# A change to a kernel

A Trainium2 kernel in Tile. Each change is traced through the code before it is run; then its result is given, and at the end why.

## The inputs

From the reference program:

~~~python
kernel_name = 'mk_gnn_preln_d1_gnn_r8_06bf6d'
_drawn_inputs = setup_inputs
def setup_inputs(seed: int=0):
    np.random.seed(seed)
    _w = jnp.asarray
    def _rec_inputs():
        import jax
        import jax.numpy as jnp
        _gk = jax.random.key(seed)
        x = -0.0003713 + 1 * jax.random.normal(jax.random.fold_in(_gk, 1), (12500, 256), jnp.float32)
        _s = jax.random.randint(jax.random.fold_in(_gk, 2), (100000,), 0, 12500, jnp.int32)
        _d = jax.random.randint(jax.random.fold_in(_gk, 3), (100000,), 0, 12500, jnp.int32)
        _loop = jnp.arange(12500, dtype=jnp.int32)
        src = jnp.concatenate([_s, _d, _loop])
        dst = jnp.concatenate([_d, _s, _loop])
        _o = jnp.argsort(dst, stable=True)
        src = src[_o]
        dst = dst[_o]
        edge_type_8 = jax.random.randint(jax.random.fold_in(_gk, 12), (212500,), 0, 8, jnp.int32)
        return (x, src, dst, edge_type_8)
    x, src, dst, edge_type_8 = _rec_inputs()
    def _L0_gnn_setup():
        import jax, jax.numpy as jnp
        import numpy as np
        N_NODES = 6250
        N_EDGES = 100000
        IN_FEAT = 256
        OUT_FEAT = 256
        NUM_RELS = 8
        ALPHA = 0.5
        key = jax.random.key(seed)
        k1, k2, k3, k4, k5, k6 = jax.random.split(key, 6)
        x = jax.random.normal(k1, (N_NODES, IN_FEAT), dtype=jnp.float32)
        edge_index = jax.random.randint(k2, (2, N_EDGES), 0, N_NODES, dtype=jnp.int64)
        edge_type = jax.random.randint(k3, (N_EDGES,), 0, NUM_RELS, dtype=jnp.int64)
        gain = float(np.sqrt(2.0))
        lim_w = gain * float(np.sqrt(6.0 / (IN_FEAT + OUT_FEAT)))
        weight = jax.random.uniform(k4, (NUM_RELS, IN_FEAT, OUT_FEAT), dtype=jnp.float32, minval=-lim_w, maxval=lim_w)
        loop_weight = jax.random.uniform(k5, (IN_FEAT, OUT_FEAT), dtype=jnp.float32, minval=-lim_w, maxval=lim_w)
        h_bias = jnp.zeros((OUT_FEAT,), dtype=jnp.float32)
        return {'edge_index': edge_index, 'x': x, 'edge_type': edge_type, 'weight': weight, 'h_bias': h_bias, 'loop_weight': loop_weight}
    _L0_gnn_all = _L0_gnn_setup()
    _L0_gnn_in = {k: v for k, v in _L0_gnn_all.items() if k in ('weight', 'h_bias', 'loop_weight')}
    del _L0_gnn_all
    return {'x': x, 'src': src, 'dst': dst, 'edge_type_8': edge_type_8, 'L0_gnn_weight': _L0_gnn_in['weight'], 'L0_gnn_h_bias': _L0_gnn_in['h_bias'], 'L0_gnn_loop_weight': _L0_gnn_in['loop_weight']}
def setup_inputs(seed=0):
    import zlib
    import numpy as np
    out = dict(_drawn_inputs(seed))
    spreads = {'L0_gnn_h_bias': (0.0, 0.31)}
    factors = {}
    for name, (base, spread) in spreads.items():
        noise = np.random.default_rng([zlib.crc32(name.encode()), seed]).standard_normal(out[name].shape)
        drawn = base * np.exp(spread * noise) if base else spread * noise
        out[name] = jnp.asarray(drawn.astype(out[name].dtype))
    for name, factor in factors.items():
        out[name] = (out[name] * factor).astype(out[name].dtype)
    return out
~~~

## The kernel

This version passes the check below. Parts that the changes do not touch are left out, as marked.

~~~python
import dataclasses
from contextlib import ExitStack
import concourse.bass as bass
import concourse.tile as tile
from concourse import mybir
from concourse.masks import make_identity, make_lower_triangular
from concourse._compat import with_exitstack
F32 = mybir.dt.float32
BF16 = mybir.dt.bfloat16
U8 = mybir.dt.uint8
I32 = mybir.dt.int32
AF = mybir.ActivationFunctionType
ALU = mybir.AluOpType
AX = mybir.AxisListType
PSUM = bass.MemoryType.PSUM
DRAM = bass.MemoryType.DRAM
SYNC_DEP = mybir.DependencyInfo(mybir.DependencyClass.Sync, mybir.DependencyReason.DATA)
DVE = mybir.EngineType.DVE
SP = mybir.EngineType.SP
ACT = mybir.EngineType.Activation
P = 128
EPS = 1e-5
ALPHA = 0.5
XG = 4
EDGES = 271
TURN = 16
RAW = 112
SPAN = TURN * EDGES
BEFORE = 6
WIDE = 312
SHIFT = 6
LASTS = 22
PLACES = 32
TURNS = 256
NEAR = 8
WIN = 22
REACH = ((0, 13), (0, 22))
GROUP = 128
SLOTS = 6
CLEARED = 3
RING = GROUP * SLOTS
MSGS = 66
AHEAD = 64
STARTED = 24
STEEP = 2
NARROW = 170
SLOPE = 5
NEXT = 24
CLOSE = 8
SINGLE = 28
FETCH = 4
SOURCES = 32
BY_SP = (0, 2)
HOLD = 8
FAR = 36
COUNTERS = 4
QUAD = 4
LEAD = 4
PAIR = 2
LAG = 1
BANKS = 4
DELAY = 6
# ... lines 63 to 68 stand in the diff
PREP = 232
LOADED = 20
EARLY = 44
SETTLE = 4
ROOM = 5
SHARE = 1.15
OVERDUE = 24
REGS = 16
class Plan:
    def __init__(self, N, E):
        U = PAIR * P
        first = RAW * U
        self.NU = NU = -(-E // U) if E <= first else RAW + -(-(E - first) // EDGES)
        self.EU = E - (NU - 1) * U if E <= first else E - first - (NU - RAW - 1) * EDGES
        self.NB = NB = 1 + -(-max(0, NU - RAW) // P)
        self.NT = NU * PAIR - (1 if self.EU <= P else 0)
        self.rate = N / E * EDGES
        s = 6.5 * (E / 4) ** 0.5 + EDGES
        lines = [(U, 0), (EDGES, first - RAW * EDGES)]
        last = (1.05 * EDGES, 1.05 * (first - RAW * EDGES) - 0.05 * E - 0.8 * EDGES + s)
        self.low = [(a * N / E, (b - s) * N / E) for a, b in [*lines, last]]
        self.high = [(a * N / E, (b + s) * N / E) for a, b in lines]
        self.starts = list(range(0, N, GROUP))
        self.ends = self.starts[1:] + [N]
        self.NG = len(self.starts)
        self.last = [
            min([NU - 1, *(int((e + 2 - b) / a) + 1 for a, b in self.low)]) for e in self.ends]
        self.last[-1] = NU - 1
        self.first = [
            max(0, min(int((s - WIN - 2 - b) / a) for a, b in self.high) - 1) if s else 0
            for s in self.starts]
        self.blocks = [
            [k for k in range(1, NB)
             if max(a * (RAW + P * (k - 1)) + b for a, b in self.low) <= e + NEAR
             and max(a * min(NU - 1, RAW + P * k - 1) + b for a, b in self.high) + WIN + LASTS + 2 >= s]
            for s, e in zip(self.starts[::XG], self.starts[XG::XG] + [N])]
        self.typed = min([q for q, b in enumerate(self.blocks) if b], default=len(self.blocks))
        assert XG * self.typed >= SLOTS
def general_path(tc, x, src, dst, etype, bias, out, h32, w, wl, ident):
    nc = tc.nc
    N, D = x.shape
    E = src.shape[0]
    KC = D // P
    R = w.shape[2] // D
    with tc.tile_pool(name="gd", bufs=1, space=DRAM) as gd, \
            tc.tile_pool(name="gc", bufs=1) as gc, \
            tc.tile_pool(name="gs", bufs=1) as gs, \
            tc.tile_pool(name="gp", bufs=1, space=PSUM) as gp:
        hx = gd.tile([N * R, D], F32, name="hx")
        acc = gd.tile([N + P, D], F32, name="gacc")
        before = gc.tile([P, P], F32, name="before")
        make_lower_triangular(nc, before, val=1.0, diag=False)
        spare = gc.tile([P, 1], F32, name="spare")
        nc.gpsimd.iota(spare, pattern=[[0, 1]], base=N, channel_multiplier=1,
                       allow_small_or_imprecise_dtypes=True)
        bias_bc = gc.tile([P, D], F32, name="bias_bc")
        nc.sync.dma_start(
            bias_bc, bass.AP(tensor=bias.tensor, offset=bias.offset, ap=[[0, P], [1, D]]))
        def at(a, start, n):
            return a[start : start + n] if isinstance(start, int) else a[bass.ds(start, n)]
        def nodes(d0, n):
            hr = gs.tile([P, D], F32, name="g_hr")
            nc.sync.dma_start(hr[:n], at(h32, d0, n))
            xr = gs.tile([P, D], F32, name="g_xr")
# ... lines 133 to 138 left out
            ph = gp.tile([P, D], F32, name="g_ph")
# ... lines 140 to 144 left out
            hs = gs.tile([P, R, D], F32, name="g_hs")
            for r in range(R):
                pr = gp.tile([P, D], F32, name="g_pr")
                for c in range(KC):
                    nc.tensor.matmul(
                        pr[:n], ht[:, c, :n], w[:, c, r * D : (r + 1) * D],
# ... lines 151 to 154 left out
        def edges(e0, n):
# ... lines 156 to 162 left out
            row = gs.tile([P, P], I32, name="g_row")
            nc.sync.dma_start(row[:n, :n], at(dst, e0, n).unsqueeze(0).to_broadcast([n, n]))
            same = gs.tile([P, P], F32, name="g_same")
            nc.vector.tensor_copy(same[:n, :n], row[:n, :n])
# ... lines 167 to 178 left out
                of[:n], c["s"][:n], float(R), c["t"][:n], op0=ALU.mult, op1=ALU.add)
            m = gs.tile([P, D], F32, name="g_m")
            nc.gpsimd.indirect_dma_start(
                out=m[:n], out_offset=None, in_=hx[:, :],
                in_offset=bass.IndirectOffsetOnAxis(ap=of[:n, 0:1], axis=0))
            ps = gp.tile([P, D], F32, name="g_ps")
            nc.tensor.matmul(ps[:n], same[:n, :n], m[:n], start=True, stop=True)
            ss = gs.tile([P, D], F32, name="g_ss")
            nc.vector.tensor_copy(ss[:n], ps[:n])
            nc.gpsimd.indirect_dma_start(
                out=acc[:, :], out_offset=bass.IndirectOffsetOnAxis(ap=to[:n, 0:1], axis=0),
                in_=ss[:n], in_offset=None, compute_op=ALU.add)
        for body, total in ((nodes, N), (edges, E)):
            if total // P:
                with tc.For_i(0, total // P * P, P) as i:
                    body(i, P)
            if total % P:
                body(total // P * P, total % P)
        nc.sync.dma_start(out, acc[:N])
@with_exitstack
def kernel_body(
    ctx: ExitStack,
    tc: tile.TileContext,
    x: bass.AP,
    src: bass.AP,
    dst: bass.AP,
    etype: bass.AP,
    weight: bass.AP,
    bias: bass.AP,
    loop_weight: bass.AP,
    out: bass.AP,
):
    nc = tc.nc
    N, D = x.shape
    E = src.shape[0]
    R = weight.shape[0]
    KC = D // P
    C = R * max(n for _, n in REACH)
    assert KC * R * WIN <= 512
    plan = Plan(N, E)
    NT = plan.NT
    U = PAIR * P
    NU = plan.NU
    EU = plan.EU
    NB = plan.NB
    TB, SB = (R - 1).bit_length(), SHIFT
    assert R == 1 << TB and N << (TB + SB) < 1 << 24
    assert RAW <= P and RAW % REGS == 0 and WIDE - U < 1 << SB and SPAN < N and P % TURN == 0 and BEFORE + EDGES < WIDE
    scale = ALPHA**0.5
    loop_scale = (1.0 - ALPHA) ** 0.5
    dram = ctx.enter_context(tc.tile_pool(name="dram", bufs=1, space=DRAM))
    h32 = dram.tile([N, D], F32, name="h32")
    h32_bytes = h32.bitcast(U8).rearrange("n d -> (n d)").unsqueeze(0)
    const = ctx.enter_context(tc.tile_pool(name="const", bufs=1))
    ident = const.tile([P, P], F32, name="ident")
    eps = const.tile([P, 1], F32, name="eps")
    ones = const.tile([P, 1], F32, name="ones")
    w = const.tile([P, KC, R * D], F32, name="w")
    wl = const.tile([P, KC, D], F32, name="wl")
    low = const.tile([P, NB], F32, name="low")
    high = const.tile([P, NB], F32, name="high")
    counts = const.tile([P, NB], F32, name="counts")
# ... lines 241 to 246 stand in the diff
    flag = const.tile([1, 1], I32, name="flag")
    NK = -(-N // RING)
    wraps = const.tile([P, NK], F32, name="wraps")
    def row_of(u):
        return (0, u) if u < RAW else (1 + (u - RAW) // P, (u - RAW) % P)
    def place_of(t):
        u, i = divmod(t, PAIR)
        half = 0 if PAIR * u + 1 == NT else PAIR - 1 - i
        b, row = row_of(u)
        return b, half, row
    with ExitStack() as main:
        ring = main.enter_context(tc.tile_pool(name="ringp", bufs=1))
        acc = ring.tile([P, KC, R, RING + 2 * WIN], F32, name="acc")
        ep = main.enter_context(tc.tile_pool(name="ep", bufs=1))
        rowp = main.enter_context(tc.tile_pool(name="rowp", bufs=ROWS))
        idx = main.enter_context(tc.tile_pool(name="idx", bufs=2))
        cols = main.enter_context(tc.tile_pool(name="cols", bufs=2))
        small = main.enter_context(tc.tile_pool(name="small", bufs=4))
        msgs = main.enter_context(tc.tile_pool(name="msgs", bufs=MSGS // PAIR))
        ohs = main.enter_context(tc.tile_pool(name="ohs", bufs=2 + LEAD // QUAD))
        early = main.enter_context(tc.tile_pool(name="early", bufs=1))
        marks = main.enter_context(tc.tile_pool(name="marks", bufs=1))
        selves = main.enter_context(tc.tile_pool(name="selves", bufs=SLOTS + 1))
        types = main.enter_context(tc.tile_pool(name="types", bufs=2))
        ps_e = main.enter_context(tc.tile_pool(name="ps_e", bufs=1, space=PSUM))
        banks = [ps_e.tile([P, 512], F32, name=f"ps{i}") for i in range(BANKS)]
        ps_c = main.enter_context(tc.tile_pool(name="ps_c", bufs=1, space=PSUM))
        fixed = ps_c.tile([P, 512], F32, name="fixed")
        iota_f = fixed[:, :C]
        packed = fixed[:, C : C + WIDE].bitcast(I32)
        assert C + WIDE <= 512
        ps_d = main.enter_context(tc.tile_pool(name="ps_d", bufs=1, space=PSUM))
        pt = ps_d.tile([P, 512], F32, name="pt")
        ps_o = main.enter_context(tc.tile_pool(name="ps_o", bufs=1, space=PSUM))
        outs = [ps_o.tile([P, 2, D], F32, name=f"po{i}") for i in range(2)]
        msg, oh, offsets, kind = {}, {}, {}, {}
        firsts, stops, loops, marked, typed, gidx, col = {}, {}, {}, {}, {}, {}, {}
        added, zeroed = {}, {}
        single, fetches = {}, {SP: [], ACT: []}
        counters = [tc.alloc_semaphore(f"rows{i}") for i in range(COUNTERS)]
        fetched, summed = {}, {}
        state = {"h32": None}
        runs = {}
        def in_run(kind, i, last):
            name, count = runs.get(kind, (None, 0))
            key = f"{kind}{count}"
            if last:
                if name is not None:
                    tc.declare_fence(i.ins, group=key)
                runs[kind] = (None, count + 1)
            else:
                tc.no_tile_sem_insts.add(i.ins.name)
                tc.add_to_no_dep_group(key, i.ins)
                runs[kind] = (key, count)
            return i
        def load_indices(b):
            nat = {name: ep.tile([P, WIDE + 1], I32, name=f"nat_{name}") for name in "std"}
            if b == 0:
                for name, a in (("s", src), ("d", dst), ("t", etype)):
                    nc.sync.dma_start(nat[name][:, :U], bass.AP(
                        tensor=a.tensor, offset=a.offset, ap=[[U, P], [1, U]]))
                return nat
            rows_ = min(P, NU - RAW - (b - 1) * P)
            first = RAW * U + (b - 1) * P * EDGES
            begins = [first + r * EDGES - BEFORE for r in range(rows_)]
            full = sum(e + WIDE + 1 <= E for e in begins)
            spans = [first + k * SPAN for k in range(-(-rows_ // TURN))]
            nat["spans"] = small.tile([P, 2], I32, name="spans")
# ... lines 315 to 319 left out
            for name, a, more in (("s", src, 0), ("d", dst, 1), ("t", etype, 0)):
# ... lines 321 to 324 left out
                for r in range(full, rows_):
# ... lines 326 to 330 left out
            for k, e in enumerate(spans):
                n = min(TURN, rows_ - k * TURN)
# ... lines 333 to 336 left out
        def turned(got, cols, to):
            def turn():
                for i in range(PAIR):
                    half = slice(i * P, (i + 1) * P)
                    in_run("turns", nc.tensor.transpose(
# ... lines 342 to 350 left out
        def kept_sources(b, got):
            def keep():
                single[b] = idx.tile([P, P], I32, name="single")
                nc.vector.tensor_single_scalar(
                    single[b], got["sf"][:, :P], float(D * 4), op=ALU.mult)
# ... lines 356 to 364 left out
        def sources(b, got):
            if b == 0:
                def copy():
                    nc.vector.tensor_copy(work_tile(got, "sf", 2)[:, :U], got["s"][:, :U])
                return [copy, *turned(
# ... lines 370 to 373 left out
            def spans():
                got["from_"] = small.tile([P, 1], F32, name="from_")
                nc.vector.tensor_tensor(got["from_"], got["spans"][:, 0:1], steps, op=ALU.add)
                got["kept"] = small.tile([P, 1], F32, name="kept")
# ... lines 378 to 382 left out
            def stays():
                nc.vector.tensor_scalar(
                    work_tile(got, "stay", 1), got["rise"], 0.0, None, op0=ALU.is_equal)
                firsts[b] = small.tile([P, 1], F32, name="firsts")
# ... lines 387 to 411 left out
        def last_edges(b, got):
# ... lines 413 to 434 left out
            def number():
                got["ends"] = small.tile([P, 1], F32, name="number")
                nc.vector.tensor_reduce(got["ends"], got["end"][:, :EDGES], AX.X, ALU.add)
                stops[b] = small.tile([P, 1], F32, name="ends")
                nc.vector.tensor_tensor(stops[b], firsts[b], got["ends"], op=ALU.add)
            def kept():
# ... lines 441 to 443 left out
                loops[b] = small.tile([P, 2, PLACES + LASTS], BF16, name="loops")
# ... lines 445 to 448 left out
            def begins():
                at = small.tile([P, LASTS], I32, name="at")
# ... lines 451 to 457 left out
        def columns(b, got):
            halves = [(slice(i * P, (i + 1) * P), o, n)
                      for i, (o, n) in enumerate(REACH if b < NB - 1 else ((0, WIN), (0, WIN)))]
            def bases():
                if b == 0:
                    got["first"] = got["d"][:, 0:1]
                else:
                    up = small.tile([P, 1], I32, name="up")
                    nc.vector.tensor_single_scalar(
                        up, got["rest"][:, 0:1], TB, op=ALU.logical_shift_right)
                    got["first"] = small.tile([P, 1], F32, name="first")
                    nc.vector.tensor_tensor(got["first"], up, got["from_"], op=ALU.add)
                got["base"] = small.tile([P, 1], F32, name="base")
                nc.vector.tensor_scalar(
                    got["base"], got["first"], low[:, b : b + 1], high[:, b : b + 1],
# ... lines 473 to 500 left out
            def offs():
                off = small.tile([P, 1], F32, name="off")
                nc.vector.tensor_tensor(off, got["from_"], got["base"], op=ALU.subtract)
                got["add"] = small.tile([P, PAIR], F32, name="add")
                for i, (_, o, _) in enumerate(halves):
# ... lines 506 to 508 left out
            def fits():
                fit = got["fit"] = small.tile([P, 1], F32, name="fit")
# ... lines 511 to 513 left out
                far = small.tile([P, 4], F32, name="far")
                nc.vector.tensor_tensor(far[:, 0:1], got["first"], got["base"], op=ALU.subtract)
# ... lines 516 to 528 left out
            def moved():
                work_tile(got, "col", 2)
                for i, (h, _, _) in enumerate(halves):
# ... lines 532 to 545 left out
            def sum_():
                got["valid"] = small.tile([P, 1], F32, name="valid")
# ... lines 548 to 559 left out
        def places(b, got):
            def wraps_():
                got["wrapped"] = small.tile([P, NK], F32, name="wrapped")
                nc.vector.tensor_scalar(
                    got["wrapped"], wraps, got["base"][:, 0:1], None, op0=ALU.is_lt)
            def turns():
                got["turns"] = small.tile([P, 1], F32, name="turns")
                nc.vector.tensor_reduce(got["turns"], got["wrapped"], AX.X, ALU.add)
            def position():
                got["pos"] = small.tile([P, 1], F32, name="pos")
# ... lines 570 to 574 left out
            def keep():
                place[b] = small.tile([1, P], I32, name="offs")
                nc.vector.tensor_copy(place[b], pt[0:1, :P])
            return [wraps_, turns, position, lambda: shared(turn, [(2, keep)], wait=SETTLE)]
        def verdict(got):
            def count():
                got["count"] = small.tile([P, 1], F32, name="count")
                nc.vector.tensor_reduce(got["count"], counts, AX.X, ALU.add)
            def total():
                nc.tensor.matmul(pt[0:1, 0:1], got["count"], ones, start=True, stop=True)
            def differs():
                nc.vector.tensor_scalar(flag, pt[0:1, 0:1], float(E), None, op0=ALU.not_equal)
            def compare():
                shared(total, [(2, differs)], wait=SETTLE)
            return [count, compare]
        place = {}
        jobs, active, writes, background = [], [], [], []
        done = {"norm": 0, "weights": False, "late": [], "tile": None, "free": 0, "step": False}
        def shared(first, then, ready=lambda: True, wait=0):
            if done["tile"] is None:
                first()
                for _, f in then:
                    f()
                return
            jobs.append((first, list(then), ready, done["tile"] + wait, done["step"]))
        def advance(t):
            if active:
                at, f, _ = active[0]
                if t is None and writes:
                    writes.pop(0)[2]()
                elif (t is None or at <= t) and not writes:
                    active.pop(0)
                    f()
                    if not active:
                        done["free"] = done["tile"] + ROOM
                return
            for k, (first, then, ready, at, of_step) in enumerate(jobs):
                if ready() and (t is None or max(at, done["free"]) <= t):
                    jobs.pop(k)
                    first()
                    active.extend((done["tile"] + d, f, of_step) for d, f in then)
                    return
        def step():
            while held():
                advance(None)
            done["step"] = True
            background.pop(0)[1]()
            done["step"] = False
        def held():
            return any(j[-1] for j in active) or any(j[-1] for j in jobs)
        def prepare(b):
            got = {}
            return [
                lambda: got.update(load_indices(b)), *sources(b, got), *last_edges(b, got),
                *columns(b, got), *places(b, got), *(verdict(got) if b == NB - 1 else [])]
        pieces = []
        for d in range(0, N, XG * P):
            k = min(XG, (N - d) // P)
            pieces += [(d, k, P)] if k else []
            if (N - d) // P < XG and (N - d) % P:
                pieces.append((d + k * P, 1, N - d - k * P))
        def rows_of(a, i):
# ... lines 637 to 653 stand in the diff
            stats, parts = bunch[0], bunch[1:]
            bunch.clear()
            rows_ = [(row, n) for r, n, _ in parts for row in r]
            k = len(rows_)
            halves = stats[:, :k, :].rearrange("p k (h c) -> p k h c", h=2)
            both = small.tile([P, 2 * BATCH, 3], F32, name="both")
            nc.vector.tensor_tensor(both[:, :k, :], halves[:, :, 0, :], halves[:, :, 1, :], op=ALU.add)
            spread = small.tile([P, 2 * BATCH], F32, name="spread")
            nc.vector.tensor_tensor(
                spread[:, :k], halves[:, :, 0, 1], halves[:, :, 1, 1], op=ALU.subtract)
            nc.vector.scalar_tensor_tensor(
                spread[:, :k], spread[:, :k], D / 4.0, spread[:, :k], op0=ALU.mult, op1=ALU.mult)
            nc.vector.tensor_tensor(spread[:, :k], spread[:, :k], both[:, :k, 2], op=ALU.add)
            rstd = small.tile([P, 2 * BATCH], F32, name="rstd")
            nc.scalar.activation(rstd[:, :k], spread[:, :k], AF.Sqrt, bias=eps, scale=1.0 / D)
            shift = small.tile([P, 2 * BATCH], F32, name="shift")
            def after():
                nc.vector.reciprocal(rstd[:, :k], rstd[:, :k])
                nc.vector.scalar_tensor_tensor(
                    shift[:, :k], both[:, :k, 1], -0.5, rstd[:, :k], op0=ALU.mult, op1=ALU.mult)
                for j, (row, n) in enumerate(rows_):
                    nc.scalar.activation(
                        row, row, AF.Relu, bias=shift[:n, j : j + 1], scale=rstd[:n, j : j + 1])
                for _, _, then in parts:
                    if then is not None:
                        then()
            return [after]
        xts = {}
        def load_rows(i):
            if i < len(pieces):
                _, k, n = pieces[i]
                xts[i] = rowp.tile([P, XG, D], F32, tag="rows", name="xt")
                nc.sync.dma_start(xts[i][:n, :k, :], rows_of(x, i))
        def norm_rows(i):
            d, k, n = pieces[i]
            xt = xts.pop(i)
            def rest():
                nc.sync.dma_start(rows_of(h32, i), xt[:n, :k, :])
                load_rows(i + ROWS - 2)
            moments([xt[:n, j, :] for j in range(k)], n, rest)
        def room(t):
            both = msgs.tile([P, PAIR, D], F32, name="msg")
            for i in range(PAIR):
                msg[t + i] = both[:, i, :]
        def single_rows(t):
            return (t % SINGLE == SINGLE - 1 and t + 2 * NEAR < NT
                    and state["h32"] is not None and t // QUAD * QUAD >= state["h32"] + LATE)
        def begin_fetch(t):
            if t not in msg:
                room(t - t % PAIR)
            fetched[t] = len(fetched)
            for k, r in enumerate(range(0, P, SOURCES)):
                engine = SP if k in BY_SP else ACT
                fetches[engine].append((
                    done["tile"] + HOLD,
                    lambda r=r, engine=engine: load_sources(t, r, engine)))
        def gather(t):
            if t % PAIR == 0 and t not in msg:
                room(t)
            if t % QUAD:
                kind[t] = kind[t - 1]
            else:
                kind[t] = "h" if state["h32"] is not None and t >= state["h32"] + LATE else "x"
            table = {"h": h32, "x": x}[kind[t]]
            b, i, u = place_of(t)
            if single_rows(t) and t not in fetched and t - done["tile"] >= FAR:
# ... lines 720 to 723 left out
            i = nc.gpsimd.indirect_dma_start(
                out=msg[t], out_offset=None, in_=table[:, :],
# ... lines 726 to 733 left out
        def load_sources(t, r0, engine):
            b, _, u = place_of(t)
            _, vals = nc.values_load_multi_w_load_instructions(
                single[b][u : u + 1, r0 : r0 + SOURCES], engines=[engine],
                min_val=0, max_val=(N - 1) * D * 4,
# ... lines 739 to 741 left out
            def fetch_row(i, v):
                j = queue.dma_start(
                    msg[t][r0 + i : r0 + i + 1, :].bitcast(U8), h32_bytes[:, bass.ds(v, D * 4)])
# ... lines 745 to 747 left out
                if i == 0 and k >= COUNTERS:
                    tc.add_manual_dep(
                        j.ins, summed[k - COUNTERS], SYNC_DEP, reason="counter is at rest")
            for i, v in reversed(list(enumerate(vals))):
                fetches[engine].insert(0, (0, lambda i=i, v=v: fetch_row(i, v)))
        def fetch(n):
            for list_ in fetches.values():
                for _ in range(n):
                    if list_ and list_[0][0] <= done["tile"]:
                        list_.pop(0)[1]()
# ... lines 758 to 773 left out
        def load_offsets(u0):
            n = min(REGS, NU - u0)
            b, q = row_of(u0)
            _, vals = nc.values_load_multi_w_load_instructions(
                place[b][0:1, q : q + n], engines=[DVE], min_val=0, max_val=RING - 1,
                skip_runtime_bounds_check_because="clamped to the ring where it is computed")
            for i, v in enumerate(vals):
                offsets[u0 + i] = v
        def edge_sums(t):
            m, o = msg.pop(t), oh.pop(t)
# ... lines 784 to 790 left out
            free = added.get(t // PAIR - BANKS)
            if i == 0 and free is not None and latest["pe"] is not None:
                tc.add_manual_dep(latest["pe"], free.name, SYNC_DEP, reason="bank is free")
            if i == 0 and latest["pe"] is not None:
# ... lines 795 to 799 left out
            for c in range(KC):
# ... lines 801 to 803 left out
                in_run("sums", j, end and c == KC - 1)
# ... lines 805 to 813 left out
        def add_sums(u, ps):
            empty = []
            for g in range(1, plan.NG):
                if plan.first[g] == u:
                    while plan.first[g] and (g, "slot") not in zeroed:
                        advance(None)
                    empty += [zeroed.pop(k) for k in [k for k in zeroed if k[0] == g]]
            a = acc[:, :, :, bass.ds(offsets.pop(u), WIN)]
# ... lines 822 to 832 left out
        def turn_nodes(g, pool):
            n = plan.ends[g] - plan.starts[g]
            pst = pt[:, : KC * P].rearrange("p (c d) -> p c d", c=KC)
            def turn():
                rows_ = got["h", g // XG][:, g % XG, :]
                for c in range(KC):
                    in_run("turns", nc.tensor.transpose(
                        pst[:, c, :n], rows_[:n, c * P : (c + 1) * P], ident[:n, :n]), c == KC - 1)
# ... lines 841 to 844 left out
        def begin(g):
# ... lines 846 to 849 left out
            def own(r):
# ... lines 851 to 854 left out
                in_run("own", i, r == R - 1)
                if r == R - 1:
                    zeroed[g, "slot"] = i.ins
            def write():
                for r in range(R):
                    writes.append((g, 0.42, lambda r=r: own(r)))
            shared(turn, [(2, write), (2, keep)], lambda: q in typed)
        def mark(q):
# ... lines 863 to 865 left out
            for k, b in enumerate(plan.blocks[q]):
                m = marks.tile([P, 2, XG * GROUP], BF16, tag=f"mark{k}", name="mark")
                for i, edge in enumerate((firsts[b], stops[b])):
                    in_run("marks", nc.vector.tensor_scalar(
                        m[:, i, :], line, edge, float(-plan.starts[XG * q]),
                        op0=ALU.subtract, op1=ALU.is_ge), b == plan.blocks[q][-1] and i == 1)
                marked[q].append((b, m))
        def find_types(q):
            def find():
                parts = [(b, m, i) for b, m in marked.pop(q) for i in range(2)]
                for b, m, i in parts:
                    in_run("types", nc.tensor.matmul(
# ... lines 878 to 891 left out
            def spread():
                nc.tensor.matmul(pt, ones_b[:LASTS], marked.pop(q), start=True, stop=True)
# ... lines 894 to 898 left out
        def load_groups(name, table, q):
# ... lines 900 to 903 left out
            rows_ = got[name, q] = rowp.tile([P, XG, D], F32, tag="rows", name=f"{name}r")
            if full:
                nc.sync.dma_start(
                    rows_[:, :full, :],
                    table[d0 : d0 + full * P].rearrange("(k p) d -> p k d", p=P))
            if rest:
                nc.sync.dma_start(rows_[:rest, full, :], table[d0 + full * P : d1])
        def group_ahead(g):
# ... lines 912 to 917 left out
            if g == 0:
                work.append((0.0, lambda: load(0)))
            if q < plan.typed:
# ... lines 921 to 923 left out
                work.append((0.4, turned_nodes))
            if k == XG - 2:
                work.append((0.0, lambda: load(q + 1)))
# ... lines 927 to 932 left out
        def group_work(g):
# ... lines 934 to 936 left out
            def product(r, c):
# ... lines 938 to 943 left out
                else:
                    lhs, rhs = acc[:, c, r, s0 : s0 + n], w[:, c, r * D : (r + 1) * D]
                i = nc.tensor.matmul(got["out", g][:n], lhs, rhs, start=(r == R and c == 0),
                                     stop=(r == R - 1 and c == KC - 1))
                latest["pe"] = in_run(
                    "loops" if r == R else "products", i, r >= R - 1 and c == KC - 1).ins
                if (r, c) == (R, 0) and g < 2:
                    tc.add_manual_dep(i.ins, done["bias"], SYNC_DEP, reason="one engine at a time")
# ... lines 952 to 954 left out
            def finish():
                q, k = divmod(g, XG)
                rows_ = got["x", q]
                nc.vector.tensor_add(rows_[:n, k, :], rows_[:n, k, :], outs[g % 2][:n, 1, :])
                nc.vector.tensor_add(rows_[:n, k, :], rows_[:n, k, :], got["out", g][:n])
                if XG * (q + 1) >= plan.NG:
                    nc.sync.dma_start(out[d0 : d0 + n], rows_[:n, k, :])
                elif k == XG - 1:
                    first = plan.starts[XG * q]
                    nc.sync.dma_start(
                        out[first : d0 + n].rearrange("(k p) d -> p k d", p=P), rows_)
# ... lines 966 to 979 left out
            def last():
                done["late"].append((done["tile"] + REST, finish))
            work = []
            for r in [R, *range(R)]:
                for c in range(KC):
                    work.append((0.55, lambda r=r, c=c: product(r, c)))
            work.append((0.0, last))
            return work
        with tc.manual_schedule():
# ... lines 989 to 995 left out
            tid = small.tile([P, NB], I32, name="tid")
# ... lines 997 to 1001 left out
            nc.vector.memset(ones, 1.0)
            nc.vector.memset(ones_b, 1.0)
            nc.vector.memset(zero, 0.0)
            head = len(sources(0, {}))
            for f in load[1 : 1 + head]:
                f()
            for t in range(min(STARTED, NT)):
                gather(t)
            gathered = min(STARTED, NT)
            for bound, lines in ((low, plan.low), (high, plan.high)):
                whole = small.tile([P, NB], I32, name="whole")
                f = small.tile([P, NB], F32, name="bound_f")
                nc.vector.tensor_scalar(f, tid, *lines[0], op0=ALU.mult, op1=ALU.add)
                for a, b in lines[1:]:
                    other = small.tile([P, NB], F32, name="bound_o")
                    nc.vector.tensor_scalar(other, tid, a, b, op0=ALU.mult, op1=ALU.add)
                    nc.vector.tensor_max(f, f, other)
                nc.vector.tensor_scalar(
                    whole, f, 0.0, float(max(0, N - WIN)), op0=ALU.max, op1=ALU.min)
                nc.vector.tensor_copy(bound, whole)
            turn = small.tile([P, 1], I32, name="turn")
            nc.vector.tensor_single_scalar(turn, tid[:, 0:1], TURN - 1, op=ALU.bitwise_and)
            for column, a, b in ((steps, EDGES - U, -BEFORE), (most, -U, SPAN)):
                nc.vector.tensor_scalar(
                    column, turn, float(a), float(b), op0=ALU.mult, op1=ALU.add)
            nc.vector.tensor_scalar(
                limit, tid[:, 0:1], float(row_of(NU - 1)[1]), float(-P if NT % PAIR else 0),
                op0=ALU.is_equal, op1=ALU.mult)
            nc.vector.tensor_scalar(limit, limit, float(U), None, op0=ALU.add)
            nc.vector.tensor_copy(line, iota_i)
            nc.vector.tensor_copy(iota_f, line[:, 1 : C + 1])
            for f in load[1 + head :]:
                f()
            nc.vector.memset(acc[:, :, :, RING:].rearrange("p c r d -> p (c r) d"), 0.0)
            for g in range(min(CLEARED, plan.NG)):
                clear(g)
            background += [(4 * (g - CLEARED), lambda g=g: clear(g))
                           for g in range(CLEARED, min(SLOTS, plan.NG))]
            def load_weights():
                bias_in = got["bias"] = rowp.tile([P, XG, D], F32, tag="rows", name="biasr")[:, 0, :]
                nc.sync.dma_start(
                    bias_in, bass.AP(tensor=bias.tensor, offset=bias.offset, ap=[[0, P], [1, D]]))
                for c in range(KC):
                    nc.sync.dma_start(
                        w[:, c, :].rearrange("p (r o) -> p r o", r=R),
                        weight[:, c * P : (c + 1) * P, :].rearrange("r p o -> p r o"))
                    nc.sync.dma_start(wl[:, c, :], loop_weight[c * P : (c + 1) * P, :])
            def scale_weights():
                for o in outs:
                    i = nc.vector.tensor_copy(o[:, 1, :], got["bias"])
                done["bias"] = i.ins.name
                for c in range(KC):
                    nc.scalar.mul(w[:, c, :], w[:, c, :], scale)
                    nc.scalar.mul(wl[:, c, :], wl[:, c, :], loop_scale)
                done["weights"] = True
            def norms_end(t):
                state["h32"] = t + AHEAD
                load_weights()
                background.append((t + 6, scale_weights))
                background.sort(key=lambda a: a[0])
            def blocks_ahead(t):
                for b in range(1, NB):
                    if t == max(0, PAIR * (RAW + P * (b - 1)) - PREP):
# ... lines 1065 to 1076 stand in the diff
            late = done["late"]
            next_group = 0
            load_offsets(0)
            after = []
            for i in range(min(FIRST, len(pieces) - 1)):
                norm_rows(i)
                if i % 2:
                    after += close()
                if len(after) > 1:
                    after.pop(0)()
            after += close()
            done["norm"] = min(FIRST, len(pieces) - 1)
            for t in range(0, 2 * BATCH, BATCH):
                after += batch(t)
                while len(after) > 1:
                    after.pop(0)()
            for t in range(0, min(NT, LEAD + 1), QUAD):
                onehots(t)
            for t in range(NT):
                done["tile"] = t
                if t + FAR >= gathered and single_rows(t + FAR):
                    begin_fetch(t + FAR)
                while gathered < min(NT, goal(t)):
                    gather(gathered)
                    gathered += 1
                fetch(FETCH)
                blocks_ahead(t)
                credit = min(0.0, credit) + SHARE - (0.52 if t % PAIR else 0.0)
                for f in after:
                    f()
                after = []
                if t % BATCH == BATCH - 1:
                    if done["norm"] < len(pieces):
# ... lines 1110 to 1115 stand in the diff
                            norm_rows(done["norm"])
                            done["norm"] += 1
                            if t % BATCH % 2 or NT <= 400 or done["norm"] == len(pieces):
                                after += close()
                    if NT <= 400:
                        for f in after:
                            f()
                        after = []
                    if done["norm"] == len(pieces):
                        for f in after:
                            f()
                        after = []
                        norms_end(t)
                if t % QUAD == 2 and t + LEAD + QUAD - 2 < NT:
                    onehots(t + LEAD + QUAD - 2)
                    credit -= 0.89
                if t % (PAIR * REGS) == 0 and t // PAIR + REGS < NU:
                    load_offsets(t // PAIR + REGS)
                ps = edge_sums(t)
                while late and late[0][0] <= t:
                    late.pop(0)[1]()
                    credit -= 0.83
                advance(t)
                while writes and credit > 0:
                    _, cost, f = writes.pop(0)
                    credit -= cost
                    f()
                if active:
                    advance(t)
                if not active:
                    advance(t)
                while (background and background[0][0] <= t and not held()
                       and (credit > 0 or background[0][0] <= t - OVERDUE)):
                    step()
                    credit -= 0.65
                budget = total = 0.0
                for _, until, c, _ in queue:
                    total += c
                    budget = max(budget, total / max(1, until - t) + 1e-9)
                while queue and (budget > 0 and t >= queue[0][0] or t >= queue[0][1]):
                    _, _, c, f = queue.pop(0)
                    budget -= c
                    f()
                if t % PAIR == PAIR - 1 or t == NT - 1:
                    waiting.append((t // PAIR, ps))
                while waiting and (len(waiting) > LAG or t == NT - 1):
                    u, ps = waiting.pop(0)
                    add_sums(u, ps)
                    while (next_group < plan.NG and plan.last[next_group] <= u
                           and (done["weights"] or (NT <= 400 and done["norm"] == len(pieces)))):
                        g = next_group
                        while background and NT <= 400:
                            step()
                        until = PAIR * (plan.first[g + SLOTS] - 3) - REST if g + SLOTS < plan.NG else NT - 1
                        ready = t + max(0, min(DELAY, NT - 1 - t - 2 * DELAY))
                        if g >= plan.NG - SOON:
                            ready = min(ready, t + 1)
                        until = max(ready, min(until, ready + int(GROUP / plan.rate * PAIR)))
                        if g >= plan.NG - SOON:
                            until = min(until, ready + DELAY)
                        if g and g % SLOTS == 0:
                            wrap(g)
                        work = [] if g else group_ahead(0)
# ... lines 1179 to 1181 left out
                        for c, f in work:
                            queue.append((ready, until, c, f))
# ... lines 1184 to 1189 left out
            while queue or late:
                if late:
                    late.pop(0)[1]()
                else:
                    queue.pop(0)[3]()
    with tc.If(state["general"]):
        general_path(tc, x, src, dst, etype, bias, out, h32, w, wl, ident)
_INS = ['x', 'src', 'dst', 'edge_type_8', 'L0_gnn_weight', 'L0_gnn_h_bias', 'L0_gnn_loop_weight']
def kernel(**inputs):
# ... lines 1199 to 1205 left out
    for name in _INS:
        a = _np.ascontiguousarray(inputs[name])
        arrays[f"in_{name}_dram"] = a
        args.append(nc.dram_tensor(f"in_{name}_dram", a.shape, _mybir.dt.from_np(a.dtype), kind="ExternalInput").ap())
    shape = tuple(inputs["x"].shape)
    args.append(nc.dram_tensor("out_0_dram", shape, _mybir.dt.float32, kind="ExternalOutput").ap())
# ... lines 1212 to 1215 left out
~~~

## The check

Each version is built for the chip and then run in the instruction-level simulator with its race detector on. The run must end, and the outputs must be finite and agree with the reference within bounds. A version can fail by a data race, a semaphore race, a deadlock, NaN or inf, wrong values, a read of memory that it has not written, or a refusal by the build. The simulator fills memory that was never written with NaN and refuses most reads of bytes that still belong to an earlier tile. Tile gives a tile its slot at its first write; tiles of one tag take their slots in the order in which the code first writes them, while other ready work may be reordered; a deadlock over slots is found when the kernel is built. The race detector takes semaphore waits and drains, with what follows from them, as order. Queue order serves between TensorE's matmuls and transposes, except in the row-tile case below; on another engine it does not order a compute instruction's write after an earlier compute instruction's read, whatever the distance. It also counts as data races, when nothing orders them, two engines on one PSUM bank and 32-partition quadrant, reads included; two matmuls from different row tiles of one tiling mode into one bank and quadrant; and two Pool instructions in which different Q7 cores both read or both write the same 16 partitions, the cores being counted from each operand's start partition. A wait on an engine's compute instruction covers its earlier compute instructions. Most reads of SBUF or PSUM bytes last written under another tensor's name are refused, padding included.

## Change 1, to the kernel above

~~~diff
--- before.py
+++ after.py
@@ -63,6 +63,7 @@
 REST = 3
 SOON = 8
 BATCH = 4
+SHARED = 3
 ROWS = 6
 FIRST = 4
 LATE = 8
@@ -241,6 +242,7 @@
     line = const.tile([P, XG * GROUP], F32, name="line")
     ones_b = const.tile([P, P], BF16, name="ones_b")
     zero = const.tile([P, 1], F32, name="zero")
+    unused = const.tile([P, D], F32, name="unused")
     steps = const.tile([P, 1], F32, name="steps")
     most = const.tile([P, 1], F32, name="most")
     limit = const.tile([P, 1], F32, name="limit")
@@ -637,17 +639,31 @@
             d, k, n = pieces[i]
             return a[d : d + k * n].rearrange("(k p) d -> p k d", p=n)
         bunch = []
-        def moments(rows_, n, then):
+        def moments(rows_, n, then, begun=None):
             if not bunch:
-                bunch.append(small.tile([P, 2 * BATCH, 6], F32, name="stats"))
+                bunch.append(small.tile([P, 2 * BATCH, 6], F32, name="stats") if begun is None else begun)
                 if n < P:
                     nc.vector.memset(bunch[0], 0.0)
             stats = bunch[0]
+            here = rows_ if begun is None else rows_[:-SHARED]
             for row in rows_:
                 k = sum(len(r) for r, _, _ in bunch[1:])
-                in_run("stats", nc.vector.bn_stats(stats[:n, k, :], row), row is rows_[-1])
+                if begun is None or len(bunch) - 1 < len(here):
+                    in_run("stats", nc.vector.bn_stats(stats[:n, k, :], row), row is here[-1])
                 bunch.append(([row], n, None))
             bunch.append(([], n, then))
+        def moments_by_scalar(stats, rows_, first):
+            n = len(rows_)
+            slots = stats[:, first : first + n, :]
+            nc.vector.memset(slots[:, :, 5], 0.0)
+            for k, row in enumerate(rows_):
+                nc.scalar.activation(
+                    unused, row, AF.Identity, scale=1.0 / D, accum_out=slots[:, k, 1:2])
+            for k, row in enumerate(rows_):
+                nc.scalar.activation(
+                    unused, row, AF.Square, bias=slots[:, k, 1:2], scale=-1.0,
+                    accum_out=slots[:, k, 2:3])
+            nc.scalar.copy(slots[:, :, 4], slots[:, :, 1])
         def close():
             if not bunch:
                 return []
@@ -1065,12 +1081,20 @@
                         for k, f in enumerate(prepare(b)):
                             background.append((t + ((LOADED if b > 1 else EARLY) + k if k else 0), f))
                         background.sort(key=lambda a: a[0])
+            begun = {}
+            def raw(t, n):
+                return [t + i for i in range(n) if kind.get(t + i) == "x"]
             def batch(t, n=BATCH):
                 done["scaled"] = t + n
-                ts = [t + i for i in range(n) if kind.get(t + i) == "x"]
+                ts = raw(t, n)
                 if ts:
-                    moments([msg[i] for i in ts], P, None)
+                    moments([msg[i] for i in ts], P, None, begun.pop(t, None))
                 return close()
+            def begin_batch(t):
+                ts = raw(t, 2 * BATCH)
+                if len(ts) == 2 * BATCH and not begun:
+                    begun[t] = small.tile([P, 2 * BATCH, 6], F32, name="stats")
+                    moments_by_scalar(begun[t], [msg[i] for i in ts[-SHARED:]], len(ts) - SHARED)
             queue = []
             waiting = []
             credit = 0.0
@@ -1110,6 +1134,7 @@
                         after = batch(t + 1 + BATCH)
                     elif done["scaled"] <= t + 1 + 2 * BATCH:
                         after = batch(done["scaled"], 2 * BATCH)
+                        after.append(lambda t=done["scaled"]: begin_batch(t))
                 elif done["norm"] < len(pieces):
                     for i in range(1 if NT > 400 else 20):
                         if done["norm"] < len(pieces):
~~~

### Trace

1. Hunks in order.
 - `SHARED = 3`: a constant.
 - `unused = const.tile([P, D], F32)`: 1 KiB per partition of SBUF, D = 256.
 - `moments`: takes an optional `begun` stats tile, and skips `bn_stats` for the last SHARED rows when it is given.
 - `moments_by_scalar`: one VectorE memset, six ScalarE ACTIVATEs with accumulator outputs, one ScalarE copy, into `stats` from `small` (bufs=4, `[P, 8, 6]` F32, 192 bytes).
 - `raw`, `batch`, `begin_batch`: `batch` pops a begun tile; `begin_batch` makes one for the next eight messages.
 - Main loop: `after.append(lambda t=done["scaled"]: begin_batch(t))` behind the batch of eight.

2. When does `begin_batch` run? The append sits in the branch `elif done["scaled"] <= t + 1 + 2 * BATCH:`, under `if t % BATCH == BATCH - 1:`, and only once `done["norm"] < len(pieces)` is false.
 - N = 12500 gives 24 pieces of 512 rows; 212 rows remain, making one piece of 128 and one of 84, so 26 pieces.
 - FIRST = 4 run before the loop, leaving 22. With NT above 400, one runs at each t that is not 3 mod 4: three per four tiles, so the 22nd is at t = 28. (EDGES = 271 and RAW = 112 with E = 212500 give NU near 791 and NT near 1580.)
 - `norms_end(28)` sets `state["h32"]` = 92, so with LATE = 8 the kind stays "x" below t = 100.

3. First trips.
 - At t = 27, `batch(t + 1 + BATCH)` = batch(32) leaves `done["scaled"]` = 36.
 - At t = 31, 36 <= 40, so batch(36, 8) runs, `scaled` becomes 44, and `begin_batch(44)` is appended. The `for f in after` loop calls it at t = 32, after that trip's gathers.
 - It needs `kind` for tiles 44 to 51. `goal` is left out, but STARTED = 24 tiles exist at the start and AHEAD = 64 is allowed for. Even a lead of 24 gives 56 at t = 32.
 - If that first one were missed, later ones follow: starts at 52, 60, 68, 76, 84 and 92. The last covers 92 to 99, all kind "x". At 100 the list is empty and nothing is begun.
 So the new code is expected to run, about seven times.

4. Does the begun tile meet its own batch? At t = 35, `scaled` 44 <= 44, and `batch(44, 8)` does `begun.pop(44, None)`. `raw(44, 8)` yields the same eight tiles, since `kind` does not change once set. `not begun` holds again before the next begin. In `moments`, `here` is rows 0 to 4; `len(bunch) - 1` runs 0 to 7, so `bn_stats` covers k = 0 to 4, and `row is here[-1]` closes the run at k = 4. Scalar slots start at `len(ts) - SHARED` = 5, covering 5, 6 and 7. Indices agree.

5. Are the values right? `close` takes `both` as the sum of the two halves, `spread` = (column 1 − column 4)² · D/4 plus the column 2 + 5 sum, and `shift` from −0.5 · `both[..., 1]`.
 - The first ACTIVATE accumulates x/D, the mean, into column 1.
 - The second accumulates (mean − x)² into column 2: the sum of squares.
 - The copy puts the mean in column 4, and the memset puts 0 in column 5. Difference 0, column sum twice the mean, squares whole: variance and shift come out right.

6. Engine legality: ScalarE takes scale, a `[P, 1]` bias and an accumulator output by the Trainium skill's ScalarE page. The operands `msg`, `unused` and `stats` are in SBUF, all F32. The memset and copy outputs are `[P, 3]` with a step of 6 elements, 4-byte aligned. Nothing here is refused by a printed rule. Repeated writes to `unused` are by one engine; nobody reads it. The bias read of column 1 follows an accumulator write on the same engine. The skill's VectorE page reports a ScalarE accumulator output read stale as the next op's `scale` operand when no semaphore stands between, and these activations are not passed through `in_run`, so Tile's tracking applies. No race is found there.

7. Who writes every byte that `close` reads? Per slot, columns 0 to 5.
 - Slots 0 to 4: `bn_stats(stats[:n, k, :], row)` writes all six.
 - Slots 5 to 7: column 1 by the first accumulators, 2 by the second, 4 by `nc.scalar.copy(slots[:, :, 4], slots[:, :, 1])`, 5 by `nc.vector.memset(slots[:, :, 5], 0.0)`.
 - Columns 0 and 3 of slots 5 to 7: no line writes them.
 Is there another fill? The memset of `bunch[0]` is under `if n < P:`, and `batch` passes n = P. `begin_batch` only makes the tile. So no.

8. Are columns 0 and 3 read? `k = len(rows_)` = 8, and `halves = stats[:, :k, :].rearrange("p k (h c) -> p k h c", h=2)` puts column 0 at h=0, c=0 and column 3 at h=1, c=0. Then:
 `nc.vector.tensor_tensor(both[:, :k, :], halves[:, :, 0, :], halves[:, :, 1, :], op=ALU.add)`
 The last index is a full slice of three, so c = 0 is read for every k. The result `both[:, :, 0]` is not used later (only `both[:, :k, 1]` and `both[:, :k, 2]` are), so the output would not show it, but the read itself takes place.

9. What lies in those bytes? With a shared tag, the four slots rotate, and by t = 32 the paired norm pieces and message batches have used them. A closed bunch of two full pieces has written all eight slots by `bn_stats`, so columns 0 and 3 at k = 5 to 7 can hold an earlier `stats` tile's counts, bytes the simulator refuses to read. If instead the begun tile sits in bytes never written, the read meets unwritten memory. Both are the same class. The read itself is refused, before any such NaN counts, so E is not the better label.

10. Remaining places. `unused` adds 1 KiB; the pool total cannot be formed from the printed lines. Slot deadlock: a begun tile is written before the next `stats` tile, and four slots exist, so no cycle appears. No semaphore line changes.

11. Ranking: the read of columns 0 and 3 of slots 5 to 7 occurs on any schedule once a begun batch closes, around t = 35. No earlier fault is found. The forecast is a refused read of unwritten or stale bytes in `close`'s `both` addition. The one dependence on a left-out line is `goal`, which only decides which batch is first.

Verdict before the run: it reads memory that it has not written, or goes out of bounds (chance of passing: 4 in 100).

### Result

The version read memory that it had not written, or went out of bounds.

~~~text
RuntimeError: Attempt to read data for sbuf tensor stats_1339 (id: 233) accessed memory that's potentially conflicting with
  - stats_1156 (line 644, id: 202)
~~~

## Trying a fix

Steps 7 to 9 found this fault: `stats_1339` is the tile being read, and `stats_1156`, written at line 644, is likely the earlier holder of its slot. Columns 0 and 3 of slots 5 to 7 need a write; widening the existing memset supplies it without changing `close`.

~~~diff
--- before.py
+++ after.py
@@ -656,5 +656,5 @@
             n = len(rows_)
             slots = stats[:, first : first + n, :]
-            nc.vector.memset(slots[:, :, 5], 0.0)
+            nc.vector.memset(slots, 0.0)
             for k, row in enumerate(rows_):
                 nc.scalar.activation(
~~~

The memset now covers all 18 elements per partition of slots 5 to 7, and `bn_stats` covers slots 0 to 4, so `close` reads only written bytes. The memset now overlaps the ScalarE writes to columns 1, 2 and 4; Tile should order them after it. No space is added. The remaining risk is a hidden fault in the accumulator outputs or in the SBUF total, which the build has already accepted. Chance of passing: 86 in 100.

The patched version passed the check.

The run confirms that, with the memset widened, the refusal is gone and no fault that it hid shows; the patched version was not run on a chip. The patch cures the undefined read by writing the bytes. It keeps the whole change, but the memset now overlaps the columns that ScalarE writes, so the first activation may have to wait for it. Narrowing the addition in `close` to columns 1 and 2 of each half was another place, not tried. The text before the patch calls `stats_1156` written at line 644; by the numbers of the diff, line 644 is the `small.tile` line in `moments` that makes the tile, and the writes come from later lines.

## Why change 1 failed

The rule comes from the check's statement: most reads of SBUF or PSUM bytes last written under another tensor's name are refused; here that holds even though the result is discarded. The reading instruction is not named; the addition into `both` is likely the one, being the first reader of whole slots.

Before the change, `bn_stats` wrote all six columns of every slot read, and the memset under `if n < P:` covered the partitions past a short piece.

By the code, a chip would take stale values only into `both[:, :, 0]`, which nothing printed uses, so only the checker objects (not run).

The trace in hindsight. Steps 7 and 8 decided it, and both hold. The message settles step 9's doubt in favour of bytes of an earlier `stats` tile. The recount agrees with step 2: 26 pieces, 22 of them after FIRST, the last at t = 28, and NU is 791. The patched version's pass in the simulator bears out steps 5 and 6 there only. Step 3 rested on the left-out `goal`, and step 6 on Tile's tracking of the accumulator outputs.

To carry over. When another engine takes over filling part of a statistics tile, list every column the old instruction wrote and every column the unchanged consumer reads, including those whose result is discarded.
